# A change to a kernel

A Trainium2 kernel in Tile. Each change is traced through the code before it is run; then its result is given, and at the end why.

## The inputs

From the reference program:

~~~python
kernel_name = 'mk_rec_standalone_d1_rec_5d73a8'
def setup_inputs(seed: int = 0):
    np.random.seed(seed)
    _w = jnp.asarray
    def _rec_inputs():
        import jax
        import jax.numpy as jnp
        _rk = jax.random.key(seed)
        r_feat = -0.000292821 + 1.00034 * jax.random.normal(jax.random.fold_in(_rk, 1), (16384, 256), jnp.float32)
        r_bids = jax.random.randint(jax.random.fold_in(_rk, 2), (16384,), 0, 8, jnp.int32)
        return r_feat, r_bids
    r_feat, r_bids = _rec_inputs()
    def _L0_rec_setup():
        import jax, jax.numpy as jnp
        import numpy as np
        B = 8
        LMAX = 3072
        IN_DIM = 256
        RED = 8
        EPS = 1e-05
        NEG = -1000000000.0
        key = jax.random.key(seed)
        ks = jax.random.split(key, 8)
        N = 16384
        d = IN_DIM
        dqk = d // RED
        feat = jax.random.normal(ks[0], (N, d), jnp.float32)
        bids = jnp.sort(jax.random.randint(ks[1], (N,), 0, B)).astype(jnp.int32)
        s = 1.0 / np.sqrt(d)
        Wq = jax.random.normal(ks[2], (d, dqk), jnp.float32) * s
        Wk = jax.random.normal(ks[3], (d, dqk), jnp.float32) * s
        Wv = jax.random.normal(ks[4], (d, d), jnp.float32) * s
        Wt = jax.random.normal(ks[5], (d, d), jnp.float32) * s
        gamma = jnp.ones((d,), jnp.float32)
        beta = jnp.zeros((d,), jnp.float32)
        return {'feat': feat, 'bids': bids, 'Wq': Wq, 'Wk': Wk, 'Wv': Wv, 'Wt': Wt, 'gamma': gamma, 'beta': beta}
    _L0_rec_all = _L0_rec_setup()
    _L0_rec_in = {k: v for k, v in _L0_rec_all.items() if k in ('Wq', 'Wk', 'Wv', 'Wt', 'gamma', 'beta', )}
    del _L0_rec_all
    return {
        "r_feat": r_feat,
        "r_bids": r_bids,
        "L0_rec_Wq": _L0_rec_in["Wq"],
        "L0_rec_Wk": _L0_rec_in["Wk"],
        "L0_rec_Wv": _L0_rec_in["Wv"],
        "L0_rec_Wt": _L0_rec_in["Wt"],
        "L0_rec_gamma": _L0_rec_in["gamma"],
        "L0_rec_beta": _L0_rec_in["beta"],
    }
~~~

## The kernel

This version passes the check below. Parts that the changes do not touch are left out, as marked.

~~~python
from contextlib import ExitStack
import concourse.bass as bass
import concourse.tile as tile
from concourse import mybir
from concourse.bass import ds, ts
from concourse.masks import make_identity
from concourse._compat import with_exitstack
F32 = mybir.dt.float32
I32 = mybir.dt.int32
BF16 = mybir.dt.bfloat16
F16 = mybir.dt.float16
AF = mybir.ActivationFunctionType
# ... lines 13 to 16 left out
P = 128
NB = 8
LMAX = 3072
EPS = 1e-5
NEG = -1.0e9
CH = 512
CT = CH // P
CAP = (LMAX // CH + 1) * CH
FT = 6
FW = FT * P
LT = 3
# ... lines 28 to 42 left out
):
    nc = tc.nc
    N, D = feat.shape
    DQ = wq.shape[1]
    J = N // P
    DH = D // P
    assert J == P and N == P * J and DH == 2 and DQ == 32
    const = ctx.enter_context(tc.tile_pool(name="const", bufs=1))
# ... lines 51 to 55 left out
    ident = const.tile([P, P], F32, name="ident")
    make_identity(nc, ident)
    ones = const.tile([P, P], F32, name="ones")
# ... lines 59 to 63 left out
    eps_t = const.tile([P, 1], F32, name="eps_t")
    nc.vector.memset(eps_t, EPS)
    ridx = const.tile([P, J], I32, name="ridx")
    with ExitStack() as att:
        keep = att.enter_context(tc.tile_pool(name="keep", bufs=1))
        n_bc = keep.tile([P, NB], F32, name="n_bc")
# ... lines 70 to 73 left out
        wvt = keep.tile([P, DH, D], F32, name="wvt")
        with ExitStack() as prep:
            pp = prep.enter_context(tc.tile_pool(name="prep", bufs=1))
# ... lines 77 to 80 left out
            PS = LMAX // J
            bs_i = pp.tile([P, J], I32, name="bs_i")
            nc.vector.memset(bs_i, -1)
            nc.sync.dma_start(bs_i[0 : P - PS, :], bids2[PS:P, :])
            wv_sb = pp.tile([P, DH, D], F32, name="wv_sb")
            nc.scalar.dma_start(wv_sb, wv.rearrange("(h p) m -> p h m", p=P))
            wt_sb = pp.tile([P, DH, D], F32, name="wt_sb")
# ... lines 88 to 103 left out
            irow = pp.tile([P, P], F32, name="irow")
            iota_f(irow, [[1, P]], 0, 0, [P, P], "irow_i")
            pcol = pp.tile([P, 1], F32, name="pcol")
            iota_f(pcol, [[0, 1]], 0, 1, [P, 1], "pcol_i")
            ecol = pp.tile([P, NB], F32, name="ecol")
            iota_f(ecol, [[1, NB]], 0, 0, [P, NB], "ecol_i")
            iota_f(iota_r, [[1, CAP]], 0, 0, [P, CAP], "iota_r_i")
            tri = pp.tile([P, P], F32, name="tri")
# ... lines 112 to 114 left out
            wvT = pp.tile([P, DH, D], F32, name="wvT")
# ... lines 116 to 127 left out
            b_f = pp.tile([P, J], F32, name="b_f")
            nc.vector.tensor_copy(b_f, b_i)
            bs_f = pp.tile([P, J], F32, name="bs_f")
            nc.vector.tensor_copy(bs_f, bs_i)
            first = pp.tile([P, NB], F32, name="first")
# ... lines 133 to 135 left out
            less = pp.tile([NB, P], F32, name="less")
            hit = pp.tile([NB, P], F32, name="hit")
            mid = pp.tile([NB, 1], F32, name="mid")
            go = pp.tile([NB, 1], F32, name="go")
# ... lines 140 to 173 left out
            st_bc = pp.tile([P, NB], F32, name="st_bc")
# ... lines 175 to 194 left out
            below, above, neg, same = tmp("below"), tmp("above"), tmp("neg"), tmp("same")
# ... lines 196 to 214 left out
            cbeg = pp.tile([P, NB], F32, name="cbeg")
# ... lines 216 to 221 left out
            base, n1 = pp.tile([P, NB], F32, name="base"), pp.tile([P, NB], F32, name="n1")
# ... lines 223 to 275 left out
            part = tmp("part")
# ... lines 277 to 283 left out
        seg = att.enter_context(tc.tile_pool(name="seg", bufs=1))
        work = att.enter_context(tc.tile_pool(name="work", bufs=2))
# ... lines 286 to 290 left out
        acc = seg.tile([P, CT, D], F32, name="acc")
        den = seg.tile([P, CT], F32, name="den")
        nmax = seg.tile([P, CT], F32, name="nmax")
        for b in range(NB):
# ... lines 295 to 314 left out
            with tc.tile_pool(name=f"psA{b}", bufs=2, space=PSUM) as psA:
# ... lines 316 to 348 left out
            with tc.tile_pool(name=f"psB{b}", bufs=2, space=PSUM) as psB:
# ... lines 350 to 404 left out
    tt = [fin.tile([P, GT, D], F32, name=f"tt{g}") for g in range(J // GT)]
# ... lines 406 to 454 left out
class Op:
    __slots__ = (
        "n", "eng", "emit", "dma", "when", "seq", "waits", "needed", "bit", "val",
        "know", "slot", "loose", "carrier", "quiet",
    )
class Program:
# ... lines 461 to 471 left out
        self.when = None
# ... lines 473 to 476 left out
    def box(self, ap):
        name = ap.tensor.name
        pat = [tuple(x) for x in ap.ap]
        if name not in self.where:
            lo = ap.offset
            hi = lo + sum((n - 1) * s for s, n in pat) + 1
            return name, 0, 1, lo, hi
        space, base, elem = self.where[name]
# ... lines 485 to 503 left out
        o.eng, o.emit, o.dma, o.when = eng, emit, dma, self.when
        o.needed, o.bit, o.val, o.slot, o.carrier = False, None, 0, None, None
# ... lines 506 to 563 left out
        base = self.known[eng]
# ... lines 565 to 596 left out
    def register(self, eng, e, ap, hi, lo=0):
# ... lines 598 to 626 left out
        done, at = set(), {e: 0 for e in ENGINES}
# ... lines 628 to 638 left out
    def run(self):
# ... lines 640 to 648 left out
        def emit(e, o):
            for d in o.waits:
                if d.dma:
                    e.wait_ge(rings[d.eng][d.slot], d.val)
# ... lines 653 to 657 left out
            elif o.dma:
                i.then_inc(rings[o.eng][o.slot], 16)
            elif o.needed and o.when is None:
                i.then_inc(sems[o.eng], 1)
        def stream(eng):
            ops = order[eng]
            def go(e):
                k = 0
                while k < len(ops):
                    o = ops[k]
                    if o.when is None:
                        emit(e, o)
                        k += 1
                        continue
                    end = k
                    while end < len(ops) and ops[end].when == o.when:
                        end += 1
                    with e.If(self.regs[(eng, o.when[0])] > o.when[1]):
                        for x in ops[k:end]:
                            emit(e, x)
                    k = end
# ... lines 679 to 688 left out
        self.pg, self.when = pg, when
    def __enter__(self):
        self.old, self.pg.when = self.pg.when, self.when
    def __exit__(self, *_):
        self.pg.when = self.old
class Fast(Program):
    def given(self, e, k):
        return _Given(self, (e, k))
    def mm(self, out, lhsT, rhs, start=True, stop=True):
        return self.op(
            "PE", lambda e: e.matmul(out, lhsT, rhs, start=start, stop=stop, skip_group_check=True),
            [lhsT, rhs], [out],
        )
    def tr(self, out, in_, ident):
        return self.op("PE", lambda e: e.transpose(out, in_, ident), [in_, ident], [out])
# ... lines 704 to 708 left out
    def copy(self, eng, out, in_):
        if eng == "ACT":
            return self.op("ACT", lambda e: e.copy(out, in_), [in_], [out])
        return self.op(eng, lambda e: e.tensor_copy(out, in_), [in_], [out])
    def tt(self, out, a, b, op, eng="DVE"):
        return self.op(eng, lambda e: e.tensor_tensor(out, a, b, op), [a, b], [out])
    def ts(self, out, a, s1, op0, s2=None, op1=ALU.bypass, accum=None, eng="DVE"):
        more = [x for x in (s1, s2) if x is not None and not isinstance(x, (int, float))]
        outs = [out] if accum is None else [out, accum]
        return self.op(
            eng,
            lambda e: e.tensor_scalar(out, a, s1, s2, op0, op1, accum_out=accum)
            if accum is not None
            else e.tensor_scalar(out, a, s1, s2, op0, op1),
            [a, *more], outs,
        )
    def stt(self, out, a, s, b, op0, op1, accum=None):
        more = [s] if not isinstance(s, (int, float)) else []
        outs = [out] if accum is None else [out, accum]
        return self.op(
            "DVE",
            lambda e: e.scalar_tensor_tensor(out, a, s, b, op0, op1, accum_out=accum)
            if accum is not None
            else e.scalar_tensor_tensor(out, a, s, b, op0, op1),
            [a, b, *more], outs,
        )
    def red(self, out, in_, op=ALU.add):
        return self.op("DVE", lambda e: e.tensor_reduce(out, in_, AX.X, op), [in_], [out])
    def scan(self, out, a, b):
        return self.op(
            "DVE", lambda e: e.tensor_tensor_scan(out, a, b, 0.0, ALU.mult, ALU.add), [a, b], [out]
        )
    def recip(self, out, in_):
        return self.op("DVE", lambda e: e.reciprocal(out, in_), [in_], [out])
    def tr32(self, out, in_):
        return self.op("DVE", lambda e: e.transpose(out, in_), [in_], [out])
    def set(self, eng, out, value):
        return self.op(eng, lambda e: e.memset(out, value), [], [out])
    def iota(self, out, pattern, mult):
        return self.op(
            "POOL",
            lambda e: e.iota(
                out, pattern=pattern, base=0, channel_multiplier=mult, allow_small_or_imprecise_dtypes=True
            ),
            [], [out],
        )
    def dma(self, queue, out, in_, after=()):
        return self.op(queue, lambda e: e.dma_start(out, in_), [in_], [out], dma=True, after=after)
# ... lines 757 to 774 left out
def fast_path(nc, feat, bids, wq, wk, wv, wt, gamma, beta, out, bad):
    N, D = feat.shape
    DQ = wq.shape[1]
    J = N // P
    DH = D // P
    assert J == P and N == P * J and DH == 2 and DQ == 32
    GT = 8
    NG = J // GT
    NL = NB + 1
    TT = NB * FT
    QA, QB = 4 * P, 2 * P
    pg = Fast(nc)
# ... lines 787 to 806 left out
    xs = new("xs", [P, TT, D])
    tk = new("tk", [P, TT, D])
    hot = new("hot", [P, NG // 2, GT, P], BF16)
    pa, vs, q, k = [None] * 2, [None] * 2, [None] * 2, [None] * 2
    lm = new("lm", [P, NL, J + 3], BF16)
    ge = new("ge", [P, 2, FT * P], BF16)
    it16 = new("it16", [P, FT * P], F16)
# ... lines 814 to 816 left out
    vs[0] = new("vs0", [P, FT, D + 1])
# ... lines 818 to 820 left out
    vs[1] = new("vs1", [P, FT, D + 1])
    pb = new("pb", [P, FT, QB])
    w4, wvt = new("w4", [P, DH, P]), new("wvt", [P, DH, D])
# ... lines 824 to 828 left out
    ident, ones, irow = new("ident", [P, P]), new("ones", [P, P]), new("irow", [P, P])
    ones_n = new("ones_n", [P, P])
    acc = new("acc", [P, 2, D])
    by_reads = new("by_reads", [P, 3, P])
    ecat = new("ecat", [P, 2, D])
    xl, tl = new("xl", [P, LT, D]), new("tl", [P, LT, D])
# ... lines 835 to 841 left out
    pcol, pm, emod = new("pcol", [P, 1]), new("pm", [P, 1]), new("emod", [P, 1])
    ecol, rcol = new("ecol", [P, NB]), new("rcol", [P, FT])
    cbeg, cend, n_bc = new("cbeg", [P, NL]), new("cend", [P, NL]), new("n_bc", [P, NL])
    n_1 = new("n_1", [P, NL])
    later = new("later", [P, 2])
    mask, idx, idg = new("mask", [P, TT]), new("idx", [P, TT + LT], I32), new("idg", [P, TT + LT], I32)
    reads_r, rdens = new("reads_r", [P, TT]), new("rdens", [P, TT])
    jc, lr, pad = new("jc", [P, FT]), new("lr", [P, FT]), new("pad", [P, FT])
    xsum, negx, cqk, rc = new("xsum", [P, 2]), new("negx", [P, 2]), new("cqk", [P, 1]), new("rc", [P, 1])
    eidx, ridl, idxo = new("eidx", [P, 1], I32), new("ridl", [P, LT], I32), new("idxo", [P, LT], I32)
    eps_t, spot, spot2 = new("eps_t", [P, 1]), new("spot", [P, 1]), new("spot2", [P, 1])
    armf, arm = new("armf", [1, NB]), new("arm", [1, 2 * NB], I32)
    upto = new("upto", [1, NB], I32)
    tiles_i, writes = new("tiles_i", [1, NB], I32), new("writes", [1, 1], I32)
    gb = new("gb", [P, 2, 32])
# ... lines 857 to 864 left out
    both = new("both", [P, 2, 2, NB])
    we = new("we", [2 * NB, P])
    cnt_f, turn_of = new("cnt_f", [P, NL]), new("turn_of", [1, NG])
# ... lines 868 to 878 left out
    wv_sb, wt_sb, wvT = tmp("wv_sb", [P, DH, D]), tmp("wt_sb", [P, DH, D]), tmp("wvT", [P, DH, D])
    zt = tmp("zt", [P, D])
    b_i, bs_i = (tmp(x, [P, J], I32) for x in ("b_i", "bs_i"))
    tri, onesb, sm, sa, sc_ = (
        tmp("tri", [P, P], BF16), tmp("onesb", [P, P], BF16), tmp("sm", [P, P]), tmp("sa", [P, P]),
        tmp("sc", [P, P]),
    )
    bs_f, own0, own1, neg = (tmp(x, [P, J]) for x in ("bs_f", "own0", "own1", "neg"))
    nwi, wfl = tmp("nwi", [P, 2], I32), tmp("wfl", [P, 2])
    less, hit1, hit2, popc, stv, lowp = (
        tmp(x, [P, NB]) for x in ("less", "hit1", "hit2", "popc", "stv", "lowp")
    )
    graw = tmp("graw", [P, 2, 32])
    o3 = tmp("o3", [P, NB, J])
    m3, w3 = tmp("m3", [P, NB, J]), tmp("w3", [P, NB, J])
    br_i = tmp("br_i", [P, J], I32)
    b_f, br_f, tok, same, own = (tmp(x, [P, J]) for x in ("b_f", "br_f", "tok", "same", "own"))
    lose, reads, row = (tmp(x, [P, J]) for x in ("lose", "reads", "row"))
    pci = tmp("pci", [P, 1], I32)
    st_bc, st_lo, st_hi = (tmp(x, [P, NB]) for x in ("st_bc", "st_lo", "st_hi"))
# ... lines 899 to 903 left out
    grp, parts_i = tmp("grp", [1, NB]), tmp("parts_i", [P, 1], I32)
    room.enter_context(nc.sbuf_tensor("arena", [P, (end - start + 127) // 4], F32))
    bank = []
    for i in range(8):
        h = room.enter_context(nc.psum_tensor(f"ps{i}", [P, 512], F32))
        pg.place(h, f"PS{i}", 0, 4)
        bank.append(h)
    ps_s, ps_o, ps_m = bank[0:4], bank[4:6], bank[6:8]
    turn = [0]
    def nb():
        turn[0] += 1
        return ps_m[turn[0] % 2]
    ORDER = (0, 1, 2, 3, 4, 5, 6, 15, 14, 13, 12, 7, 8, 9, 10, 11)
    t_rows = nc.dram_tensor("t_rows", [NB * FW, D], F32, kind="Internal").ap()
    row_of = nc.dram_tensor("row_of", [N, 1], I32, kind="Internal").ap()
    reads_of = nc.dram_tensor("reads_of", [N, 1], F32, kind="Internal").ap()
    edge_of = nc.dram_tensor("edge_of", [N], BF16, kind="Internal").ap()
    def over_j(x, n=NB):
        return x.unsqueeze(2).to_broadcast([P, n, J])
    def over_e(x, n=NB):
        return x.unsqueeze(1).to_broadcast([P, n, J])
    def by_token(dst, x3):
        pg.red(dst, x3.rearrange("p e j -> p j e"))
# ... lines 927 to 968 stand in the diff
        pg.dma("SP", graw[s, 1, :], beta.rearrange("(c i) -> c i", i=32))
    def cast_bids():
        pg.copy("DVE", b_f[:], b_i[:])
    def prefix(lo, hi, ps=None):
        n = hi - lo
        ps = ps or nb()
# ... lines 975 to 994 stand in the diff
            pg.ts(mask[:, at_ : at_ + T], rcol[:, 0:T], n_1[:, e : e + 1], ALU.is_ge, NEG, ALU.mult)
            if e < NB - 2:
                pg.ts(reads_r[:, at_ : at_ + T], rcol[:, 0:T], n_bc[:, e : e + 1], ALU.is_lt)
    def list_half(e, h, ps):
        at_ = e * FT
        s3 = slice(3 * h, 3 * h + 3)
        pc = ps[:, 0 : 3 * (J + 3)].rearrange("p (t x) -> p t x", t=3)
        for t in range(3):
            for s in range(2):
                pg.mm(
                    pc[:, t, :], ge[:, s, (3 * h + t) * P : (3 * h + t + 1) * P], lm[:, e, :],
                    start=(s == 0), stop=(s == 1),
                )
        def col(c):
            return pc[:, :, J + c : J + c + 1].rearrange("p t x -> p (t x)")
        def finish():
            pg.tt(lr[:, s3], rcol[:, s3], col(0), ALU.subtract)
            pg.tt(lr[:, s3], lr[:, s3], col(1), ALU.subtract)
            for t in range(3):
                c = 3 * h + t
                pg.ts(
                    junk[t % 2][:], pc[:, t, 0:J], lr[:, c : c + 1], ALU.is_le, None, ALU.add,
                    accum=jc[:, c : c + 1],
                )
            pg.tt(jc[:, s3], jc[:, s3], pad[:, s3], ALU.add)
            pg.stt(idx[:, at_ + 3 * h : at_ + 3 * h + 3], col(2), float(J), jc[:, s3], ALU.mult, ALU.add)
            for t in range(3 * h, 3 * h + 3):
# ... lines 1022 to 1031 stand in the diff
            pg.gather(reads_r[:, m : m + 1], reads_of, idx[:, m : m + 1], N)
    def present(e, t):
        return ExitStack() if t < 4 else pg.given(e, t - 4)
    def into_xT(h, lo, hi, src):
        pg.act(xT[:, h, lo:hi], src, AF.Identity, bias=negx[:, h : h + 1])
    def xt_main(e, h):
        b = nb()
        for t in range(4):
            pg.tr(b[:, t * P : (t + 1) * P], xs[:, e * FT + t, h * P : (h + 1) * P], ident[:])
        into_xT(h, 0, QA, b[:])
    def xt_rest(e):
        b = nb()
        for t in range(4, 6):
            with present(e, t):
                for h in range(DH):
                    lo = h * QB + (t - 4) * P
                    pg.tr(b[:, lo : lo + P], xs[:, e * FT + t, h * P : (h + 1) * P], ident[:])
        with present(e, 4):
            for h in range(DH):
                into_xT(h, QA, QA + QB, b[:, h * QB : (h + 1) * QB])
    def project(e, c):
        b = nb()
        lo, n = c * QA, (QA if c == 0 else QB)
        for t in (None,) if c == 0 else (4, 5):
            at0, w = (0, QA) if t is None else ((t - 4) * P, P)
            with present(e, t or 0):
                for h in range(DH):
                    pg.mm(
                        b[:, at0 : at0 + w], w4[:, h, :], xT[:, h, lo + at0 : lo + at0 + w],
                        start=(h == 0), stop=(h == DH - 1),
                    )
        qe, ke = q[e % 2], k[e % 2]
        with present(e, 4 * c):
            pg.act(qe[0:96, lo : lo + n], b[0:96, 0:n], AF.Identity, bias=cqk[0:96, :])
            pg.act(qe[96:P, lo : lo + n], b[0:32, 0:n], AF.Identity, bias=cqk[0:32, :])
            for t in range(n // P):
                g = 32 * t
                pg.copy("DVE", ke[g : g + 32, c, :], b[96:P, t * P : (t + 1) * P])
    def values(e, c, only=None):
        b = nb()
        for i in range(2):
            t = 2 * c + i
            with present(e, t):
                for h in range(DH):
                    pg.mm(
                        b[:, i * D : (i + 1) * D], xT[:, h, t * P : (t + 1) * P], wvt[:, h, :],
                        start=(h == 0), stop=(h == DH - 1),
                    )
        with present(e, 2 * c):
            pg.copy("ACT", vs[e % 2][:, 2 * c : 2 * c + 2, 0:D], b[:].rearrange("p (t d) -> p t d", t=2))
    def scores(e, c, tiles):
        qe, ke = q[e % 2], k[e % 2]
        def bank_of(t, lo, w):
            at0 = lo + (QB if t >= 4 and c == 1 else 0)
            return ps_s[t % 4][:, at0 : at0 + w]
        def product(t, lo, w):
            g = slice(32 * (t % 4), 32 * (t % 4) + 32)
            pg.mm(bank_of(t, lo, w), ke[g, t // 4, :], qe[g, c * QA + lo : c * QA + lo + w])
        if c == 0:
            for t in tiles:
                with present(e, t):
                    product(t, 0, QA)
            for t in tiles:
                with present(e, t):
                    m = e * FT + t
                    pg.act(pa[e % 2][:, t, :], bank_of(t, 0, QA), AF.Exp, bias=mask[:, m : m + 1])
# ... lines 1098 to 1101 left out
        with pg.given(e, 1):
            for t in range(5):
                product(t, P, P)
            product(5, 0, QB)
        for k_, parts in ((0, [(t, 0, P) for t in range(5)]), (1, [(t, P, P) for t in range(5)] + [(5, 0, QB)])):
# ... lines 1107 to 1110 left out
    def attend(e, u):
        po = ps_o[u % 2]
        src, w = (pa[e % 2], u) if u < 4 else (pb, u - 4)
        for t in (0, 1, 2, 4, 5, 3):
            with present(e, max(t, u)):
                pg.mm(
                    po[:, 0 : D + 1], src[:, t, w * P : (w + 1) * P], vs[e % 2][:, t, :],
                    start=(t == 0), stop=(t == 3),
                )
    def attended(e, u):
        po = ps_o[u % 2]
        m = e * FT + u
        last = e == NB - 1
        with present(e, u if last else 0):
            pg.recip(rdens[:, m : m + 1], po[:, D : D + 1])
        if last and u >= 4:
            pg.set("DVE", spot2[:], 0.0)
        with present(e, u if last else 0):
            pg.act(tk[:, m, :], po[:, 0:D], AF.Identity, scale=rdens[:, m : m + 1])
            if last:
                pg.act(sq[m % 4][:], po[:, 0:D], AF.Square, scale=rdens[:, m : m + 1])
        if last and u >= 4:
            pg.copy("ACT", spot[:], ones[:, 0:1])
        if u in (3, 5):
            lo, n = (0, 4) if u == 3 else (4, 2)
            r = e * FW + lo * P
            pg.dma(
                "SP", t_rows[r : r + n * P, :].rearrange("(t p) d -> p t d", p=P),
                tk[:, e * FT + lo : e * FT + lo + n, :],
            )
    def mark(po):
        pg.mm(po[:, 510:511], ident[:], ones[:, 0:1])
    def square(e, u):
        m = e * FT + u
        pg.act(sq[m % 4][:], tk[:, m, :], AF.Square)
    def moments(e, u):
        m = e * FT + u
        one = reads_r[:, m : m + 1]
        pg.stt(acc[:, 0, :], tk[:, m, :], one, acc[:, 0, :], ALU.mult, ALU.add)
        pg.stt(acc[:, 1, :], sq[m % 4][:], one, acc[:, 1, :], ALU.mult, ALU.add)
# ... lines 1151 to 1193 stand in the diff
        pg.stt(own1[:], tok[:], st_hi[:, e : e + 1], own1[:], ALU.is_lt, ALU.mult)
        pg.stt(lose[:], tok[:], st_bc[:, e : e + 1], same[:], ALU.is_lt, ALU.mult)
# ... lines 1196 to 1239 stand in the diff
    values(0, 1)
    scores(0, 0, range(4, 6))
    values(0, 2)
# ... lines 1243 to 1249 stand in the diff
            if work:
                work.pop(0)()
    def everyone():
        def a():
            pg.tt(m3[:], over_e(b_f[:]), over_j(ecol[:]), ALU.is_equal)
        def b():
            pg.tt(w3[:], m3[:], over_j(st_bc[:]), ALU.mult)
        def c():
            by_token(pos[:], w3[:])
            pg.tt(pos[:], tok[:], pos[:], ALU.subtract)
        def d():
            pg.ts(below[:], pos[:], -float(LMAX), ALU.is_lt)
            pg.ts(above[:], pos[:], float(LMAX), ALU.is_ge)
            pg.ts(neg[:], pos[:], 0.0, ALU.is_lt)
            pg.tt(lose[:], neg[:], below[:], ALU.subtract)
            pg.tt(lose[:], lose[:], same[:], ALU.mult)
            pg.tt(own[:], below[:], above[:], ALU.add)
            pg.tt(own[:], own[:], lose[:], ALU.add)
# ... lines 1268 to 1279 stand in the diff
            def by_g(x):
                return x.unsqueeze(1).to_broadcast([1, NB, NG])
            pg.ts(g16[:], irow[0:1, 0:NG], float(GT * P), ALU.mult)
            pg.tt(gcmp[:], by_e(st_hi[0:1, :]), by_g(g16[:]), ALU.is_gt)
            pg.ts(g16[:], g16[:], float(GT * P), ALU.add)
            pg.tt(gcmp2[:], by_g(g16[:]), by_e(st_lo[0:1, :]), ALU.is_gt)
            pg.tt(gcmp[:], gcmp[:], gcmp2[:], ALU.mult)
            pg.tt(gcmp[:], gcmp[:], by_g(turn_of[:]), ALU.mult)
            pg.red(grp[:], gcmp[:], ALU.max)
            pg.ts(upto[:], grp[:], 1.0, ALU.max)
            pg.copy("DVE", armf[:], tiles_i[:])
            pg.red(grp[:, 0:1], armf[:])
            pg.ts(writes[:], grp[:, 0:1], float(4 * NB + LT), ALU.add, 16.0, ALU.mult)
            pg.ts(over[:, 0:NB], n_bc[:, 0:NB], float(FW), ALU.is_ge)
            pg.ts(over[:, NB:NL], n_bc[:, NB:NL], float(LW), ALU.is_ge)
        def h():
            pg.copy("DVE", br_f[:], br_i[:])
            pg.tt(reads[:], br_f[:], b_f[:], ALU.is_equal)
            pg.stt(reads[:], pos[:], 0.0, reads[:], ALU.is_ge, ALU.mult)
            pg.tt(reads[:], reads[:], own[:], ALU.add)
            pg.dma("SP", reads_of.rearrange("(p j) x -> p (j x)", j=J), reads[:])
        return [a, b, c, d, f, g, h, g2]
    def tables():
        def a():
            pg.ts(frow[:], ecol[:], float(FW), ALU.mult)
            pg.stt(gbase[:], frow[:], 1.0, cbeg[:, 0:NB], ALU.subtract, ALU.add)
            pg.tt(w3[:], lm[:, 0:NB, 0:J], over_j(gbase[:]), ALU.add)
# ... lines 1307 to 1309 left out
        def c():
            by_token(row[:], w3[:])
            pg.copy("DVE", row_i[:], row[:])
            pg.dma("SP", row_of.rearrange("(p j) x -> p (j x)", j=J), row_i[:])
            pg.ts(row1[:], row[:], 1.0, ALU.add)
            pg.tt(row1[:], row1[:], own[:], ALU.mult)
        def side_row(side, a_, c_):
            def go():
                pg.ts(at1[:], pos[:], float(a_), ALU.is_equal)
                pg.stt(at2[:], pos[:], float(c_), at1[:], ALU.is_equal, ALU.add)
                pg.tt(at2[:], at2[:], row1[:], ALU.mult)
                pg.tt(w3[:], m3[:], over_e(at2[:]), ALU.mult)
                pg.red(both[:, 0, side, :], w3[:])
            return go
        def side_count(side, off):
            def go():
                pg.tt(w3[:], m3[:], over_e(off), ALU.mult)
                pg.red(both[:, 1, side, :], w3[:])
            return go
        def g():
            ps = ps_s[3]
            pg.mm(ps[:, 0 : 2 * NB], ones[:], both[:, 0, :, :].rearrange("p s e -> p (s e)"))
            pg.mm(ps[0 : 2 * NB, 256 : 256 + P], both[:, 1, :, :].rearrange("p s e -> p (s e)"), ones[:])
            e_ps = ps[:, 0 : 2 * NB].rearrange("p (s e) -> p s e", s=2)
            pg.ts(edge[:], e_ps, 0.0, ALU.is_equal)
            pg.stt(zrow[:], frow[:], 1.0, n_bc[:, 0:NB], ALU.add, ALU.add)
# ... lines 1336 to 1338 left out
            pg.ts(we[:], ps[0 : 2 * NB, 256 : 256 + P], 1.0 / N, ALU.mult)
            pg.ts(parts_i[:], pci[:], 2 * NB - 1, ALU.bitwise_and)
            pg.copy("DVE", emod[:], parts_i[:])
            pg.ts(parts_i[:], pci[:], 6 * NB, ALU.bitwise_and)
            pg.ts(later[:, 0:1], parts_i[:], float(2 * NB), ALU.is_ge, -1.0, ALU.mult)
            pg.ts(later[:, 1:2], parts_i[:], float(4 * NB), ALU.is_ge, -1.0, ALU.mult)
            pg.stt(
                pick[:], irow[:, 0 : 2 * NB], emod[:], edge[:].rearrange("p s e -> p (s e)"),
                ALU.is_equal, ALU.mult, accum=ecf[:],
            )
            pg.ts(zrow[:, 0:1], ecf[:], float((NB - 1) * FW), ALU.is_gt, float(N), ALU.mult)
            pg.stt(eidx[:], ecf[:], 1.0, zrow[:, 0:1], ALU.subtract, ALU.add)
        def h():
            pg.ts(at1[:], b_f[:], 99.0, ALU.subtract)
            pg.tt(at2[:], at1[:], below[:], ALU.mult)
            pg.stt(at1[:], at1[:], float(NB), above[:], ALU.add, ALU.mult)
            pg.stt(at_h[:], at2[:], 99.0, at1[:], ALU.add, ALU.add)
            pg.dma("SP", edge_of.rearrange("(p j) -> p j", j=J), at_h[:])
        def i():
            ed = edge[:].rearrange("p s e -> p (s e)").unsqueeze(1).to_broadcast([P, NB, 2 * NB])
            for u in range(FT):
                pg.ts(
                    sel[:, u, :].rearrange("p (r c) -> p r c", r=NB), ed, float((NB - 1) * FW + 1), ALU.subtract,
                    rcol[:, u : u + 1], ALU.is_equal,
# ... lines 1363 to 1365 left out
    def others():
        pg.ts(idxo[:], idx[:, TT : TT + LT], float(LMAX), ALU.add)
        for t in range(LT):
            pg.gather(ridl[:, t : t + 1], row_of, idxo[:, t : t + 1], N)
        for t in range(LT):
            pg.gather(xl[:, t, :], feat, idx[:, TT + t : TT + t + 1], N, track=False)
        for t in range(LT):
            pg.gather(tl[:, t, :], t_rows[0 : (NB - 2) * FW, :], ridl[:, t : t + 1], (NB - 2) * FW)
    def one_hot():
        C = NG // 2
        def part(c):
            def go():
                x = eb[c % 2]
                pg.set("DVE", x[:], 99.0)
                for r in range(2):
                    pg.dma(
                        "SP", x[64 * r : 64 * r + 6 * NB, :],
                        edge_of[ORDER[2 * c + r] * GT * P : (ORDER[2 * c + r] + 1) * GT * P].unsqueeze(0).to_broadcast(
                            [6 * NB, GT * P]
                        ),
                    )
            def end():
                pg.ts(hot[:, c, :, :], eb[c % 2][:].rearrange("e (p i) -> e i p", i=GT), emod[:], ALU.is_equal)
            return go, end
        ps = [part(c) for c in range(C)]
        todo = [ps[0][0]]
        for c in range(C):
            if c + 1 < C:
# ... lines 1394 to 1406 stand in the diff
        pg.dma("SP", fb[i % NF][:], feat3[ORDER[i]], after)
    def repeated(t):
        pg.act(ecat[:, 1, :], tl[:, t, :], AF.Square)
# ... lines 1410 to 1426 stand in the diff
        if e == 2:
            work.extend(one_hot())
            work.append(choose)
        ahead = e + 2
        LTs = FT if ahead < NB else LT
        for u in range(FT):
            if ahead <= NB and u == 0:
                first = list_half(ahead, 0, ps_s[2])
            attend(e, u)
            if ahead <= NB and u == 0:
# ... lines 1437 to 1443 stand in the diff
                values(n, 0)
            if u == 5:
                values(n, 1)
            attended(e, u)
            if u == 0:
                if ahead <= NB and LTs == FT:
                    second()
                if ahead == NB:
                    others()
                xt_main(n, 0)
                xt_main(n, 1)
            if u == 1:
                xt_rest(n)
                project(n, 0)
                scores(e, 1, None)
            if u == 3:
                project(n, 1)
                scores(n, 0, range(4))
            if u == 4:
                scores(n, 0, range(4, 6))
            if u == 5:
                values(n, 2)
            for x in ready:
                moments(*x)
# ... lines 1468 to 1473 left out
            if e == 0 and u in (1, 5):
                pg.copy("ACT", spot[:], ones[:, 0:1])
# ... lines 1476 to 1484 left out
            if e == 4 and u == 3:
                pg.set("POOL", tk[:, TT - 2 : TT, :], 0.0)
                pg.register("POOL", "writes", writes[:], 16 * (6 * NB + LT), 16 * (4 * NB + LT))
                for e_ in range(NB):
                    pg.register("POOL", ("g", e_), upto[0:1, e_ : e_ + 1], NG, 1)
                    pg.register("POOL", e_, tiles_i[0:1, e_ : e_ + 1], 2)
    slot(99)
# ... lines 1492 to 1496 left out
    edges = pg.gather(ecat[:, 0, :], t_rows[0 : (NB - 1) * FW, :], eidx[:], (NB - 1) * FW)
    def choose_rows(u):
        with present(e, u):
            pg.mm(b_e[:, 0:D], sel[:, u, :], tk[:, e * FT + u, :], start=False, stop=(u == 3))
    for u in range(4):
        attend(e, u)
        if u == 3:
            pg.mm(b_e[:, 0:D], ident[:], ecat[:, 0, :], start=True, stop=False)
# ... lines 1505 to 1582 left out
    def finish(w):
        pg.op("SP", lambda e: e.sem_inc(done, 1), [], [], after=[w])
# ... lines 1585 to 1627 left out
    for e in range(NB):
        pg.op("POOL", lambda x, e=e: (x.wait_ge(done, 1), x.wait_ge(done, pg.regs[("POOL", ("g", e))])), [], [])
# ... lines 1630 to 1637 left out
    pg.op("POOL", lambda x: x.wait_ge(done, NG), [], [], quiet=True)
# ... lines 1639 to 1645 left out
    first, last = min(s.num for s in held), max(s.num for s in held)
    assert (pg.loose.num, pg.done.num) == (first, first + 1)
    nc.gpsimd.sem_clear(range(first + 2, last + 1))
    nc.gpsimd.wait_ge(pg.loose, pg.regs[("POOL", "writes")])
    nc.gpsimd.sem_inc(pg.done, 1)
    nc.gpsimd.dma_reset(range(first, last + 1))
    nc.gpsimd.sem_clear(range(first, first + 2))
# ... lines 1653 to 1696 left out
~~~

## The check

Each version is built for the chip and then run in the instruction-level simulator with its race detector on. The run must end, and the outputs must be finite and agree with the reference within bounds. A version can fail by a data race, a semaphore race, a deadlock, NaN or inf, wrong values, a read of memory that it has not written, or a refusal by the build. The simulator fills memory that was never written with NaN and refuses most reads of bytes that still belong to an earlier tile. Tile gives a tile its slot at its first write; tiles of one tag take their slots in the order in which the code first writes them, while other ready work may be reordered; a deadlock over slots is found when the kernel is built.

## Change 1, to the kernel above

~~~diff
--- before.py
+++ after.py
@@ -927,42 +927,57 @@
     bids2 = bids.rearrange("(p j) -> p j", j=J)
     PS = LMAX // J
     pg.dma("SP", b_i[:], bids2)
-    for h in range(1):
-        pg.dma("ACT", wv_sb[:], wv.rearrange("(h p) m -> p h m", p=P))
-        pg.dma("ACT", wt_sb[:], wt.rearrange("(h p) m -> p h m", p=P))
-    for g in range(3):
-        pg.dma("ACT", w4[:, :, g * DQ : (g + 1) * DQ], wq.rearrange("(h p) m -> p h m", p=P))
-    pg.dma("ACT", w4[:, :, 3 * DQ : 4 * DQ], wk.rearrange("(h p) m -> p h m", p=P))
+    pg.dma("SP", w4[:, :, 0:DQ], wq.rearrange("(h p) m -> p h m", p=P))
+    pg.dma("SP", w4[:, :, 3 * DQ : 4 * DQ], wk.rearrange("(h p) m -> p h m", p=P))
+    pg.dma("ACT", wv_sb[:], wv.rearrange("(h p) m -> p h m", p=P))
+    pg.dma("ACT", wt_sb[:], wt.rearrange("(h p) m -> p h m", p=P))
     pg.iota(irow[:], [[1, P]], 0)
     pg.iota(pcol[:], [[0, 1]], 1)
+    pg.iota(pci[:], [[0, 1]], 1)
+    pg.iota(ecol[:], [[1, NB]], 0)
+    pg.set("POOL", zt[:], 0.0)
+    pg.iota(rcol[:], [[P, FT]], 1)
     pg.iota(it16[:], [[1, FT * P]], 0)
-    pg.iota(rcol[:], [[P, FT]], 1)
-    pg.iota(ecol[:], [[1, NB]], 0)
+    pg.set("POOL", bs_i[96:P, :], -1)
+    pg.set("POOL", br_i[0:32, :], -1)
     pg.iota(tok[:], [[1, J]], J)
-    pg.iota(pci[:], [[0, 1]], 1)
-    pg.set("DVE", zt[:], 0.0)
+    pg.set("DVE", ones[:], 1.0)
     pg.set("DVE", onesb[:], 1.0)
-    pg.set("DVE", ones[:], 1.0)
+    pg.ts(tri[:], irow[:], pcol[:], ALU.is_gt)
     pg.ts(pm[:], pcol[:], float(PS), ALU.is_lt)
-    pg.ts(tri[:], irow[:], pcol[:], ALU.is_gt)
-    pg.ts(ident[:], irow[:], pcol[:], ALU.is_equal)
-    pg.set("DVE", bs_i[96:P, :], -1)
-    pg.set("DVE", br_i[0:32, :], -1)
     pg.copy("DVE", lm[:, :, J + 2 : J + 3], pcol[:].unsqueeze(1).to_broadcast([P, NL, 1]))
-    pg.set("DVE", reads_r[:], 0.0)
-    pg.set("DVE", eps_t[:], EPS)
-    pg.set("DVE", ones_n[:], 1.0 / N)
-    pg.set("DVE", rdens[:], 1.0)
+    pg.ts(nwi[:, 0:1], pci[:], -1, ALU.mult)
+    pg.tt(nwi[:, 0:1], nwi[:, 0:1], pci[:], ALU.bitwise_and)
+    pg.copy("DVE", wfl[:, 0:1], nwi[:, 0:1])
+    pg.tt(wfl[:, 1:2], pcol[:], wfl[:, 0:1], ALU.subtract)
+    pg.tt(wfl[:, 0:1], pcol[:], wfl[:, 0:1], ALU.add)
+    pg.ts(sa[:], irow[:], pcol[:], ALU.is_ge)
+    pg.stt(sm[:], irow[:], wfl[:, 0:1], sa[:], ALU.is_lt, ALU.mult)
+    pg.ts(sc_[:], irow[:], wfl[:, 1:2], ALU.is_ge)
+    pg.tt(sm[:], sm[:], sc_[:], ALU.subtract)
+    pg.tt(sm[:], sm[:], sa[:], ALU.add)
     for eng in ENGINES:
         pg.leave(eng)
-    def zero_fill(e):
-        pg.dma("SP", xs[:, e * FT : (e + 1) * FT, :], zt[:].unsqueeze(1).to_broadcast([P, FT, D]))
-    zero_fill(0)
+    def blank(h):
+        for b in bank[h]:
+            pg.copy(
+                "ACT", b[:].rearrange("p (n c) -> p n c", n=4), ones[:].unsqueeze(1).to_broadcast([P, 4, P])
+            )
+    def zero_rows(e):
+        pg.copy("ACT", xs[:, e * FT : (e + 1) * FT, :], zt[:].unsqueeze(1).to_broadcast([P, FT, D]))
+    blank(slice(4, 6))
+    zero_rows(0)
+    blank(slice(0, 4))
+    for g in (1, 2):
+        pg.copy("ACT", w4[:, :, g * DQ : (g + 1) * DQ], w4[:, :, 0:DQ])
+    zero_rows(1)
     pg.dma("SP", bs_i[0 : P - PS, :], bids2[PS:P, :])
     pg.dma("SP", br_i[PS:P, :], bids2[0 : P - PS, :])
-    for e in range(1, NB):
-        zero_fill(e)
-    pg.set("DVE", graw[:], 0.0)
+    pg.set("POOL", reads_r[:], 0.0)
+    pg.set("POOL", eps_t[:], EPS)
+    pg.set("POOL", ones_n[:], 1.0 / N)
+    pg.set("POOL", rdens[:], 1.0)
+    pg.set("POOL", graw[:], 0.0)
     for i in range(4):
         s = slice(32 * i, 32 * i + NB)
         pg.dma("SP", graw[s, 0, :], gamma.rearrange("(c i) -> c i", i=32))
@@ -975,20 +990,27 @@
         last = lm[:, lo:hi, J - 1 : J].rearrange("p e x -> p (e x)")
         pg.mm(ps[:, 0:n], tri[:], last)
         pg.mm(ps[:, n : 2 * n], onesb[:], last)
-        pg.copy("DVE", cbeg[:, lo:hi], ps[:, 0:n])
-        pg.copy("DVE", n_bc[:, lo:hi], ps[:, n : 2 * n])
-        pg.ts(n_1[:, lo:hi], ps[:, n : 2 * n], 1.0, ALU.max)
-        pg.tt(cend[:, lo:hi], cbeg[:, lo:hi], last, ALU.add)
-        head = lm[:, lo:hi, J : J + 1].rearrange("p e x -> p (e x)")
-        rest = lm[:, lo:hi, J + 1 : J + 2].rearrange("p e x -> p (e x)")
-        pg.copy("DVE", head, cbeg[:, lo:hi])
-        pg.tt(rest, cbeg[:, lo:hi], head, ALU.subtract)
-        up = min(hi, NB)
-        pg.ts(armf[:, lo:up], n_bc[0:1, lo:up], 4.0 * P, ALU.is_ge)
-        pg.stt(tiles_i[:, lo:up], n_bc[0:1, lo:up], 5.0 * P, armf[:, lo:up], ALU.is_ge, ALU.add)
-    def list_tests(e, T):
-        pg.ts(ge[:, 0, 0 : T * P], it16[:, 0 : T * P], cbeg[:, e : e + 1], ALU.is_ge)
-        pg.ts(ge[:, 1, 0 : T * P], it16[:, 0 : T * P], cend[:, e : e + 1], ALU.is_ge, -1.0, ALU.mult)
+        def first():
+            head = lm[:, lo:hi, J : J + 1].rearrange("p e x -> p (e x)")
+            rest = lm[:, lo:hi, J + 1 : J + 2].rearrange("p e x -> p (e x)")
+            pg.copy("DVE", cbeg[:, lo:hi], ps[:, 0:n])
+            pg.copy("DVE", head, cbeg[:, lo:hi])
+            pg.tt(cend[:, lo:hi], cbeg[:, lo:hi], last, ALU.add)
+            pg.tt(rest, cbeg[:, lo:hi], head, ALU.subtract)
+        def then():
+            pg.copy("DVE", n_bc[:, lo:hi], ps[:, n : 2 * n])
+            pg.ts(n_1[:, lo:hi], ps[:, n : 2 * n], 1.0, ALU.max)
+        def last_():
+            up = min(hi, NB)
+            pg.ts(armf[:, lo:up], n_bc[0:1, lo:up], 4.0 * P, ALU.is_ge)
+            pg.stt(tiles_i[:, lo:up], n_bc[0:1, lo:up], 5.0 * P, armf[:, lo:up], ALU.is_ge, ALU.add)
+        return first, then, last_
+    def list_tests(e, T, part=None):
+        if part != 1:
+            pg.ts(ge[:, 0, 0 : T * P], it16[:, 0 : T * P], cbeg[:, e : e + 1], ALU.is_ge)
+            pg.ts(ge[:, 1, 0 : T * P], it16[:, 0 : T * P], cend[:, e : e + 1], ALU.is_ge, -1.0, ALU.mult)
+        if part == 0:
+            return
         pg.ts(pad[:, 0:T], rcol[:, 0:T], n_bc[:, e : e + 1], ALU.is_ge, float(N), ALU.mult)
         if e < NB:
             at_ = e * FT
@@ -1022,10 +1044,6 @@
                 if e < NB:
                     pg.gather(xs[:, at_ + t, :], feat, idx[:, at_ + t : at_ + t + 1], N, track=False)
         return finish
-    def make_list(e, T):
-        list_tests(e, T)
-        for h in range(T // 3):
-            list_half(e, h, nb())()
     def gather_reads(e):
         for t in range(FT):
             m = e * FT + t
@@ -1151,43 +1169,50 @@
     cast_bids()
     pg.ts(own0[:], b_f[:], 0.0, ALU.is_equal, pm[:], ALU.mult)
     pg.scan(lm[:, 0, 0:J], ones[:], own0[:])
-    prefix(0, 1)
-    list_tests(0, FT)
-    list_half(0, 0, nb())()
-    pg.ts(nwi[:, 0:1], pci[:], -1, ALU.mult)
-    pg.tt(nwi[:, 0:1], nwi[:, 0:1], pci[:], ALU.bitwise_and)
-    pg.copy("DVE", wfl[:, 0:1], nwi[:, 0:1])
-    pg.tt(wfl[:, 1:2], pcol[:], wfl[:, 0:1], ALU.subtract)
-    pg.tt(wfl[:, 0:1], pcol[:], wfl[:, 0:1], ALU.add)
-    pg.ts(sa[:], irow[:], pcol[:], ALU.is_ge)
-    pg.stt(sm[:], irow[:], wfl[:, 0:1], sa[:], ALU.is_lt, ALU.mult)
-    pg.ts(sc_[:], irow[:], wfl[:, 1:2], ALU.is_ge)
-    pg.tt(sm[:], sm[:], sc_[:], ALU.subtract)
-    pg.tt(sm[:], sm[:], sa[:], ALU.add)
-    list_half(0, 1, nb())()
+    first, then, last_ = prefix(0, 1)
     pg.ts(less[:], ecol[:], b_f[:, 0:1], ALU.is_gt)
-    ps = nb()
-    pg.mm(ps[:, 0:NB], sm[:], less[:])
-    pg.mm(ps[:, NB : NB + 1], sm[:], ones[:, 0:1])
-    pg.ts(popc[:, 0:1], ps[:, NB : NB + 1], 7.0, ALU.add, 0.5, ALU.mult)
-    pg.ts(hit1[:], ps[:, 0:NB], popc[:, 0:1], ALU.is_equal)
-    ps = nb()
-    pg.mm(ps[:, 0:NB], b_f[:], hit1[:])
-    pg.tt(less[:], ps[:, 0:NB], ecol[:], ALU.is_lt)
-    ps = nb()
-    pg.mm(ps[:, 0:NB], sm[:], less[:])
-    pg.ts(hit2[:], ps[:, 0:NB], popc[:, 0:1], ALU.is_equal)
+    sA, sB = ps_o
+    pg.mm(sA[:, 0:NB], sm[:], less[:])
+    pg.mm(sB[:, 256:257], sm[:], ones[:, 0:1])
+    first()
+    list_tests(0, FT, 0)
+    h0 = list_half(0, 0, nb())
+    then()
+    pg.ts(popc[:, 0:1], sB[:, 256:257], 7.0, ALU.add, 0.5, ALU.mult)
+    pg.ts(hit1[:], sA[:, 0:NB], popc[:, 0:1], ALU.is_equal)
+    pg.mm(sB[:, 0:NB], b_f[:], hit1[:])
+    h1 = list_half(0, 1, nb())
+    list_tests(0, FT, 1)
+    h0()
+    pg.tt(less[:], sB[:, 0:NB], ecol[:], ALU.is_lt)
+    pg.ts(ident[:], irow[:], pcol[:], ALU.is_equal)
+    def wv_turned(m):
+        b = bank[m]
+        for h in range(DH):
+            pg.tr(b[:, h * P : (h + 1) * P], wv_sb[:, h, m * P : (m + 1) * P], ident[:])
+        pg.copy("ACT", wvT[:, m, :], b[:, 0:D])
+    def wv_wt(h):
+        b = bank[2 + h]
+        for m in range(DH):
+            pg.mm(b[:, 0:D], wvT[:, m, h * P : (h + 1) * P], wt_sb[:, m, :], start=(m == 0), stop=(m == 1))
+        pg.copy("ACT", wvt[:, h, :], b[:, 0:D])
+    pg.mm(sA[:, 0:NB], sm[:], less[:])
+    wv_turned(0)
+    wv_turned(1)
+    h1()
+    pg.ts(hit2[:], sA[:, 0:NB], popc[:, 0:1], ALU.is_equal)
     pg.ts(lowp[:], less[:], pcol[:], ALU.add)
     pg.tt(lowp[:], lowp[:], hit2[:], ALU.mult)
     pg.ts(stv[:], hit1[:], pcol[:], ALU.mult, float(J), ALU.mult)
     pg.tt(stv[:], stv[:], lowp[:], ALU.add)
-    ps = nb()
-    pg.mm(ps[:, 0:NB], ones[:], stv[:])
-    pg.copy("DVE", st_bc[:], ps[:, 0:NB])
+    wv_wt(0)
+    pg.mm(sB[:, 0:NB], ones[:], stv[:])
+    pg.copy("DVE", bs_f[:], bs_i[:])
+    pg.tt(same[:], bs_f[:], b_f[:], ALU.is_equal)
+    pg.copy("DVE", st_bc[:], sB[:, 0:NB])
     pg.ts(st_lo[:], st_bc[:], -float(LMAX), ALU.add)
     pg.ts(st_hi[:], st_bc[:], float(LMAX), ALU.add)
-    pg.copy("DVE", bs_f[:], bs_i[:])
-    pg.tt(same[:], bs_f[:], b_f[:], ALU.is_equal)
+    zero_rows(2)
     def owners(e):
         pg.ts(own1[:], b_f[:], float(e), ALU.is_equal)
         pg.stt(own1[:], tok[:], st_lo[:, e : e + 1], own1[:], ALU.is_ge, ALU.mult)
@@ -1196,44 +1221,53 @@
         pg.tt(lose[:], lose[:], own1[:], ALU.mult)
         pg.tt(own1[:], own1[:], lose[:], ALU.subtract)
         pg.scan(lm[:, e, 0:J], ones[:], own1[:])
-        prefix(e, e + 1)
+    bx = [bank[0], bank[1]]
+    def turned(t):
+        for h in range(DH):
+            pg.tr(bx[h][:, t * P : (t + 1) * P], xs[:, t, h * P : (h + 1) * P], ident[:])
+    last_()
     owners(1)
-    make_list(1, FT)
+    turned(0)
+    for h in range(DH):
+        pg.red(xsum[:, h : h + 1], bx[h][:, 0:P])
+    wv_wt(1)
+    turned(1)
+    first, then, last_ = prefix(1, 2)
+    pg.ts(rc[:], n_bc[:, 0:1], float(P), ALU.min, 1.0, ALU.max)
+    pg.recip(rc[:], rc[:])
+    pg.ts(negx[:], xsum[:], rc[:], ALU.mult, -1.0, ALU.mult)
+    first()
+    list_tests(1, FT, 0)
+    turned(2)
+    for h in range(DH):
+        pg.mm(sA[:, 0:1], w4[:, h, :], negx[:, h : h + 1], start=(h == 0), stop=(h == 1))
+    for h in range(DH):
+        into_xT(h, 0, QB, bx[h][:, 0:QB])
+    h0, h1 = list_half(1, 0, ps_s[2]), list_half(1, 1, ps_s[3])
+    turned(3)
+    then()
+    list_tests(1, FT, 1)
+    pg.ts(cqk[:], sA[:, 0:1], -1.0, ALU.mult)
+    for h in range(DH):
+        into_xT(h, QB, QA, bx[h][:, QB:QA])
+    h0()
     for eng in ("PE", "ACT", "DVE"):
         pg.register(eng, 0, tiles_i[0:1, 0:1], 2)
-    for m in range(DH):
-        b = nb()
-        for h in range(DH):
-            pg.tr(b[:, h * P : (h + 1) * P], wv_sb[:, h, m * P : (m + 1) * P], ident[:])
-        pg.copy("ACT", wvT[:, m, :], b[:, 0:D])
-    for h in range(DH):
-        b = nb()
-        for m in range(DH):
-            pg.mm(b[:, 0:D], wvT[:, m, h * P : (h + 1) * P], wt_sb[:, m, :], start=(m == 0), stop=(m == 1))
-        pg.copy("ACT", wvt[:, h, :], b[:, 0:D])
-    pg.tr32(gb[:].rearrange("p s i -> p (s i)"), graw[:].rearrange("p s i -> p (s i)"))
-    for b in bank[0:6]:
-        pg.set("DVE", b[:], 1.0)
-    for i in range(2):
-        pg.set("DVE", vs[i][:, :, D : D + 1], 1.0)
-    pg.set("DVE", acc[:], 0.0)
-    pg.ts(rc[:], n_bc[:, 0:1], float(P), ALU.min, 1.0, ALU.max)
-    pg.recip(rc[:], rc[:])
-    bx = [nb(), nb()]
-    for t in range(4):
-        for h in range(DH):
-            pg.tr(bx[h][:, t * P : (t + 1) * P], xs[:, t, h * P : (h + 1) * P], ident[:])
-    for h in range(DH):
-        pg.red(xsum[:, h : h + 1], bx[h][:, 0:P])
-    pg.ts(negx[:], xsum[:], rc[:], ALU.mult, -1.0, ALU.mult)
-    for h in range(DH):
-        into_xT(h, 0, QA, bx[h][:])
-    b = nb()
-    for h in range(DH):
-        pg.mm(b[:, 0:1], w4[:, h, :], negx[:, h : h + 1], start=(h == 0), stop=(h == 1))
-    pg.ts(cqk[:], b[:, 0:1], -1.0, ALU.mult)
     project(0, 0)
     xt_rest(0)
+    h1()
+    last_()
+    for i in range(2):
+        pg.set("POOL", vs[i][:, :, D : D + 1], 1.0)
+    pg.set("POOL", acc[:], 0.0)
+    pg.set("POOL", xl[:], 0.0)
+    pg.set("POOL", tl[:], 0.0)
+    pg.set("POOL", ridl[:], NB * FW)
+    pg.set("POOL", ecat[:], 0.0)
+    for i, g in enumerate(ORDER):
+        pg.set("POOL", turn_of[:, g : g + 1], float(i + 1))
+    for e in range(3, NB):
+        pg.dma("SP", xs[:, e * FT : (e + 1) * FT, :], zt[:].unsqueeze(1).to_broadcast([P, FT, D]))
     values(0, 0)
     scores(0, 0, range(4))
     project(0, 1)
@@ -1243,7 +1277,13 @@
     mark(ps_o[0])
     pg.copy("ACT", spot[:], ones[:, 0:1])
     owners(2)
-    list_tests(2, FT)
+    first, then, last_ = prefix(2, 3)
+    first()
+    list_tests(2, FT, 0)
+    then()
+    list_tests(2, FT, 1)
+    last_()
+    pg.tr32(gb[:].rearrange("p s i -> p (s i)"), graw[:].rearrange("p s i -> p (s i)"))
     work = []
     def slot(n=1):
         for _ in range(n):
@@ -1268,12 +1308,12 @@
             pg.ts(own[:], own[:], -1.0, ALU.mult, 1.0, ALU.add)
         def f():
             pg.tt(o3[:], m3[:], over_e(own[:]), ALU.mult)
-            for e in range(3, NB):
+            for e in range(4, NB):
                 pg.scan(lm[:, e, 0:J], ones[:], o3[:, e, :])
             pg.scan(lm[:, NB, 0:J], ones[:], lose[:])
         def g():
-            prefix(3, NL, ps_s[3])
-            list_tests(3, FT)
+            for go in prefix(4, NL, ps_s[3]):
+                go()
         def g2():
             def by_e(x):
                 return x.unsqueeze(2).to_broadcast([1, NB, NG])
@@ -1394,13 +1434,6 @@
                 todo.append(ps[c + 1][0])
             todo.append(ps[c][1])
         return todo
-    def fill_rows():
-        for i, g in enumerate(ORDER):
-            pg.set("POOL", turn_of[:, g : g + 1], float(i + 1))
-        pg.set("DVE", xl[:], 0.0)
-        pg.set("DVE", tl[:], 0.0)
-        pg.set("DVE", ridl[:], NB * FW)
-        pg.set("DVE", ecat[:], 0.0)
     feat3 = feat.rearrange("(g p i) d -> g p i d", p=P, i=GT)
     out3 = out.rearrange("(g p i) d -> g p i d", p=P, i=GT)
     def group_in(i, after=()):
@@ -1410,17 +1443,20 @@
         pg.tt(acc[:, 0, :], acc[:, 0, :], tl[:, t, :], ALU.add)
         pg.tt(acc[:, 1, :], acc[:, 1, :], ecat[:, 1, :], ALU.add)
     lag, ready = [], []
-    plan_of = {(0, u): n for u, n in enumerate((0, 1, 2, 1, 1, 1))}
-    for e in range(1, NB - 1):
-        for u in range(FT):
-            plan_of[(e, u)] = 1 if e > 3 else int(u in ((0, 2, 4) if e == 1 else (0, 2, 3, 5)))
-    work.extend(everyone())
+    steps = {0: (1, 2, 3, 4, 5), 1: (0, 1, 2, 4, 5), 2: (0, 2, 3, 5), 3: (0, 1, 2, 3, 5)}
+    def third():
+        owners(3)
+        first, then, last_ = prefix(3, 4, ps_s[3])
+        first()
+        then()
+        last_()
+        list_tests(3, FT)
+    todo = everyone()
+    work.extend([*todo[0:2], third, *todo[2:]])
     for e in range(NB - 1):
         n = e + 1
         for eng in ("PE", "ACT", "DVE"):
             pg.register(eng, n, tiles_i[0:1, n : n + 1], 2)
-        if e == 0:
-            fill_rows()
         if e == 1:
             todo, choose = tables()
             work.extend(todo)
@@ -1437,7 +1473,7 @@
                 first()
                 if LTs == FT:
                     second = list_half(ahead, 1, ps_s[3])
-            slot(plan_of[(e, u)])
+            slot(int(u in steps.get(e, range(FT))))
             if u == 4 and e + 3 <= NB and e:
                 list_tests(e + 3, FT if e + 3 < NB else LT)
             if u == 4:
~~~

### Trace

1. Hunks in order.
- 927: `w4` gets two SP DMAs plus two ACT copies. Memsets move to POOL. The `sm` build moves up and `ident` moves down. New `blank` fills banks 0–5 from ACT. `zero_rows(0..1)` clears `xs` from ACT.
- 975: `prefix` returns three closures, and `list_tests` gains `part`.
- 1022: `make_list` is removed.
- 1151: the search uses `sA, sB = ps_o` (banks 4, 5). `wv_turned` and `wv_wt` use banks 0–3. `zero_rows(2)` is added.
- 1196: `owners` loses `prefix`, and `bx` becomes banks 0, 1. The lists of segment 1 use banks 2, 3. `fill_rows` is inlined on POOL. `xs` for segments 3–7 is zeroed later.
- 1243: explicit `prefix(2, 3)`; `tr32` moves.
- 1268: `f` and `g` start at segment 4.
- 1394: `fill_rows` is removed.
- 1410, 1437: new `third`, and `steps` replaces `plan_of`.

2. Ordering model. `pg.op` takes read and write lists, and `box` maps them to address ranges. Each PSUM bank is placed as its own space. The lines that derive waits (485–596) are left out. Trace order decides which value a read sees. The gathers with `track=False` are the ones to watch.

3. First writes before first reads.
- `ones` is set before `blank`, `zt` before `zero_rows`, and `pci` before `nwi`.
- `ident` is written by `pg.ts(ident[:], ...)` just ahead of `wv_turned(0)`, the first transpose printed.
- `w4[:, :, 0:DQ]` is loaded before the ACT copies, and columns 96:128 come from the `wk` DMA.
- `graw` is set before its DMAs. `bs_i[96:P]` and `br_i[0:32]` are set before theirs, with PS = 24.
- All POOL targets are SBUF. `blank` writes fp32 to PSUM from ACT, which the Trainium skill (PSUM — Partial Sum Buffer) allows for 4-byte dtypes.

4. Banks 6 and 7 through `nb()`. Does a deferred closure read a bank that was taken again?
- `prefix(0, 1)` has turn 1, so it takes `ps_m[1]`, bank 7.
- `first()` reads column 0. `h0 = list_half(0, 0, nb())` takes bank 6. `then()` reads bank 7 column 1.
- Only after that does `h1 = list_half(0, 1, nb())` overwrite bank 7. `last_` reads SBUF only.
- `prefix(1, 2)` has turn 4 and takes bank 6, after `h0()` finished. Its `then()` comes before `project(0, 0)`, the next `nb()`.
- Bank 7 columns 393:512 and bank 6 columns 393:512 stay unwritten, but `project(0, 0)` writes all 512 columns of bank 7 and the later transposes cover what `into_xT` reads in both versions.

5. Shared `ge`, `pad`, `jc`, `lr`.
- Both matmul sets of segment 0 come before `list_tests(1, FT, 0)` rewrites `ge`.
- `pad` and `n_1`: `list_tests(0, FT, 1)` follows `then()` and precedes `h0()` and `h1()`. `list_tests(1, FT, 1)` follows both.
- For segment 1, `h0()` and `h1()` run before `list_tests(2, FT, 1)`. No stale value arises.

6. Banks 4 and 5 in the search.
- `sB[:, 256:257]` is read into `popc` before `mm(sB[:, 0:NB], b_f, hit1)`.
- `sA[:, 0:NB]` is read into `hit1`, rewritten, then read into `hit2`.
- The `cqk` group in `sA[:, 0:1]` runs h = 0, 1 back to back, with no other start in bank 4 between them.
- `blank` precedes all of these, and `po[:, D]` holds finite data when `attended` reads it for skipped tiles. Column 256 of bank 5 holds the nonzero count behind `popc`, and real attention sums replace it at u = 1.

7. Banks 0–3.
- Bank 0 and bank 1: `wv_turned` writes columns 0:256 and ACT copies them out, then `turned(0)` overwrites 0:128.
- `pg.red(xsum)` on DVE reads 0:128, and `turned(1)` writes 128:256 of the same bank next. `into_xT(h, 0, QB, ...)` reads 0:256, and `turned(3)` writes 384:512 next.
- The Trainium skill (PSUM — Partial Sum Buffer) states that disjoint columns of one bank and quadrant still collide. These pairs are safe only if PSUM is tracked by bank, and those lines are left out. The one-space-per-bank placement points to bank-level tracking, but it does not prove it.
- Bank 2: `wv_wt(0)` is copied out before `list_half(1, 0, ps_s[2])`. Bank 3 follows the same order.
- `h1()` reads bank 3 before `scores(0, 0, range(4))` writes it.

8. Gathers with `track=False` into `xs`. Does the zeroing land after the gathered rows?
- Segment 0: `zero_rows(0)` is traced before `h0()`. `zero_rows(1)` and `zero_rows(2)` are likewise traced ahead of their gathers.
- Segments 3–7 are zeroed by SP DMA before the loop. The first such gather is at e = 1, u = 0.
- The body of `gather` is left out, so whether it waits on an ACT writer of `xs` is not visible. It takes `xs` as its out operand and already needed a wait behind the zeroing DMA.
- `xl` is set on POOL long before `others()` at e = 6.
- `zt` is a `tmp` buffer now read later. Its overlay with other buffers (868–878) is left out.

9. Work schedule. The queue is [a, b, third, c, d, f, g, h, g2].
- e = 0, u = 1..5 pops a, b, third, c, d. e = 1, u = 0, 1, 2, 4 pops f, g, h, g2, and u = 5 pops the first entry of `tables`.
- `third` runs at e = 0, u = 3. It rewrites `ge` and `pad` after `second()` at u = 0, and before `list_half(3, 0, ...)` at e = 1, u = 0.
- `lose` is overwritten by `owners(3)` before `d` writes it, and `f` reads the value from `d`. `w3` from `b` is untouched by `third`.
- Bank 3 in `third`: `scores(0, 1, None)` was traced at u = 1, and `scores(1, 0, range(4))` comes after the slot at u = 3.
- Bank 3 in `g` at e = 1, u = 1: `second()` finished at u = 0. With n = 5 it uses columns 0:10.
- `list_tests(4)` at e = 1, u = 4 needs `cbeg[:, 4]` from `g`, which is in place by then.

10. Registers.
- `register(eng, 0, ...)` follows `last_()` of segment 0.
- n = 1, 2, 3 are read at the tops of e = 0, 1, 2, after their `last_`. n = 4 follows `g`.
- `g2` reads all of `tiles_i`, and `turn_of` is written earlier.
- Slots: e = 0 gives 5, e = 1 gives 5, e = 2 gives 4, e = 3 gives 5, then 6 per trip. The return list of `tables` and the `gather_reads` call are left out. `h` writes `reads_of` at e = 1, u = 2, where the old plan also placed it (sixth entry popped at e = 0, u = 5 is `g`... the old counts 0, 1, 2, 1, 1, 1 give six pops, so old `h` ran at e = 1, u = 0). It is now two steps later, inside the same trip.

11. Weighing. No printed line gives a certain fault. Every moved read has a writer earlier in trace order, and every deferred closure reads its bank before reuse. The possible faults rank as follows: a bank conflict in banks 0 and 1, an unordered `xs` gather, then a late `reads_of`. The riskiest new access is the deferred read of bank 7, closed by `then()` standing before `h1 = list_half(0, 1, nb())`. The forecast is a pass, with a data race as the main alternative.

Verdict before the run: it passes the check (chance of passing: 62 in 100).

### Result

The version failed with a data race.

~~~text
RaceCondition: Serialization hazard (Pool instruction with Q7 core 6 writing SBUF partitions 96-111 then Pool instruction with Q7 core 0 writing SBUF partitions 96-111): the earlier instruction is Pool instruction #12 and engine Pool is only synchronized with Pool instructions through #4 when the current instruction issues; two Q7 cores both reading, or both writing, the same 16 SBUF partitions at the same time can corrupt data and hang the Pool engine (seen on trn2 hardware). Make the Pool engine wait for the earlier instruction's completion before it issues the current one.
Earlier instruction:
I-5125 :  PL Iota out=[dt.float16@it16_54_set:[[768, 128], [1, 768]]] pattern=[[1, 768]] base=0 channel_multiplier=0  update:S[at_POOL]++1
Current instruction:
I-5126 :  PL Memset out=[dt.int32@bs_i_157_set+12288:[[128, 32], [1, 128]]] mode=Const constant=4294967295  update:S[at_POOL]++1
~~~

## Trying a fix

Both instructions are on Pool. The earlier, #12, is `pg.iota(it16[:], ...)` over 128 partitions, so core 6 writes 96-111. The current one is the memset of `bs_i[96:P, :]`: cores are counted from its start partition 96, so core 0 writes 96-111 and core 1 writes 112-127. The two tiles differ, so no data dependency makes Pool wait; it is synchronized only through #4. The change set this off by moving that memset from DVE to POOL. The full-height iota of `tok` behind it would meet the mirror hazard. A repair must remove the shifted core mapping or wait on both sides; giving this one memset back to DVE does the former. `br_i[0:32, :]` and the other printed POOL targets start at partition 0 and may stay.

~~~diff
--- before.py
+++ after.py
@@ -939,5 +939,5 @@
     pg.iota(rcol[:], [[P, FT]], 1)
     pg.iota(it16[:], [[1, FT * P]], 0)
-    pg.set("POOL", bs_i[96:P, :], -1)
+    pg.set("DVE", bs_i[96:P, :], -1)
     pg.set("POOL", br_i[0:32, :], -1)
     pg.iota(tok[:], [[1, J]], J)
~~~

With the memset on DVE, every printed Pool compute write starts at partition 0, so each core keeps its own 16 partitions and both the `it16` and `tok` pairs are clear. The later SP load overlaps partitions 96-103 of `bs_i` and must wait for DVE, as it did before the change. No space or bank use changes. The main risk is a second fault hidden behind this early stop, in the reworked banks or the `xs` gathers. Chance of passing: 70 in 100.

The patched version passed the check.

The run confirms the cure: with the `bs_i[96:P, :]` memset on DVE, neither Pool pair is reported and no second fault appears, though the patched version was not run on a chip. That the SP load of `bs_i` waits for the DVE memset rests on the lines that derive the waits, which are left out; the run reported no race there. The patch gives up one line of the move to Pool; `br_i[0:32, :]` and the other moved memsets stay there. No other printed place needs the same mend.

## Why change 1 failed

The rule that decides the case comes from the message: two different Q7 cores may not both read, or both write, the same 16 partitions at once, even in different tensors. The Trainium skill (GPSIMD Engine Reference) agrees that consecutive Pool instructions are no barrier between cores.

The message says that this can corrupt data and hang the Pool engine, as seen on trn2 hardware.

The trace in hindsight. Step 3 stopped short at "All POOL targets are SBUF." The sentence is true, but the step tested the moved memsets for memory legality and for writer-before-reader order only. It assumed that neighbouring Pool instructions on different buffers need no wait, and no step compared their partition ranges. The diff prints `bs_i[96:P, :]` right after the full-height `it16` iota, and it is the only printed `pg.set("POOL", ...)` or `pg.iota` whose output does not start at partition 0. The trace never consulted the skill's warning about Q7 cores, which would have raised the question.

Step 10's "where the old plan also placed it" is false: `h` ran at e = 1, u = 0 before and runs at e = 1, u = 2 now, as the step then says. Step 4's claim that later transposes cover what `into_xT` reads is too strong: in `xt_rest(0)` the read of bank 6 runs under `present(e, 4)`, but the transposes of tile 5 run under `present(e, 5)`, so columns 393:512 could be read unwritten when tile 4 is present and tile 5 is not. The patched version keeps those lines.

Step 11's "No printed line gives a certain fault" is false: the printed memset of `bs_i[96:P, :]` on Pool, behind the `it16` iota, is the line that failed, and the step's ranking of faults leaves it out. The places that step 11 does rank as risks (banks 0 and 1, the `xs` gathers, late `reads_of`) all remain in the patched version, and the check reported no fault at any of them.

To carry over. When a compute instruction moves to the Pool engine, compare the start partitions and ranges of its operands with those of the Pool instructions issued before and after it. Where the start partitions differ and the ranges overlap, two cores can both read, or both write, the same 16 partitions. The later instruction then needs a wait for the earlier one's completion or an explicit drain between them, or one of the two needs another engine or a start partition that agrees with the other's, even when the buffers differ.
